# A change to a kernel

A Trainium2 kernel in Tile for eight cores. Each change is traced through the code before it is run; then its result is given, and at the end why.

## The inputs

From the reference program:

~~~python
kernel_name = 'mk_macaron_d1_jaxref_r8_5de910'
_drawn_inputs = setup_float32
def setup_float32(seed: int=0):
    np.random.seed(seed)
    _w = jnp.asarray
    def _L0_attn_setup():
        import jax, jax.numpy as jnp
        import numpy as np
        BATCH, SEQ, D_MODEL, STATE_DIM = (8, 256, 128, 128)
        def _cayley_circulant_eigenvalues(a_params, n):
            half_n = n // 2
            a_full = jnp.zeros((n,), dtype=a_params.dtype)
            a_full = a_full.at[1:half_n].set(a_params[:half_n - 1])
            a_full = a_full.at[half_n + 1:].set(-a_params[:half_n - 1][::-1])
            omega = jnp.fft.fft(a_full).imag
            w2 = omega * omega
            denom = 1.0 + w2
            return ((1.0 - w2) / denom + 1j * (-2.0 * omega / denom)).astype(jnp.complex64)
        key = jax.random.key(0)
        k1, k2, k3, k4 = jax.random.split(key, 4)
        u = jax.random.normal(k1, (BATCH, SEQ, D_MODEL), dtype=jnp.float32)
        a_params = jax.random.normal(k2, (STATE_DIM // 2,), dtype=jnp.float32) * 0.1
        B_w = jax.random.normal(k3, (STATE_DIM, D_MODEL), dtype=jnp.float32) / np.sqrt(D_MODEL).astype(np.float32)
        C_w = jax.random.normal(k4, (D_MODEL, STATE_DIM), dtype=jnp.float32) / np.sqrt(STATE_DIM).astype(np.float32)
        D = jnp.zeros((D_MODEL,), dtype=jnp.float32)
        return {'u': u, 'a_params': a_params, 'B_w': B_w, 'C_w': C_w, 'D': D}
    _L0_attn_in = _L0_attn_setup()
    def _L0_ffn_setup():
        import jax, jax.numpy as jnp
        import numpy as np
        B, S, D = (4, 256, 128)
        E = 8
        F = 512
        T = B * S
        CAP = 160
        key = jax.random.key(0)
        k1, k2, k3, k4 = jax.random.split(key, 4)
        inputs = jax.random.normal(k1, (B, S, D), dtype=jnp.float32)
        gate_w = jax.random.normal(k2, (D, E), dtype=jnp.float32) / np.sqrt(D)
        w1 = jax.random.normal(k3, (E, D, F), dtype=jnp.float32) / np.sqrt(D)
        w2 = jax.random.normal(k4, (E, F, D), dtype=jnp.float32) / np.sqrt(F)
        return {'inputs': inputs, 'gate_w': gate_w, 'w1': w1, 'w2': w2}
    _L0_ffn_in = _L0_ffn_setup()
    _d = {'L0_attn_u': _L0_attn_in['u'], 'L0_attn_a_params': _L0_attn_in['a_params'], 'L0_attn_B_w': _L0_attn_in['B_w'], 'L0_attn_C_w': _L0_attn_in['C_w'], 'L0_attn_D': _L0_attn_in['D'], 'L0_ffn_gate_w': _L0_ffn_in['gate_w'], 'L0_ffn_w1': _L0_ffn_in['w1'], 'L0_ffn_w2': _L0_ffn_in['w2']}
    _x0 = _d['L0_attn_u']
    _d['L0_attn_u'] = jax.random.normal(jax.random.fold_in(jax.random.key(0), 1), (8, 512, 128), dtype=_x0.dtype)
    del _x0
    return _d
def setup_float32(seed=0):
    import zlib
    import numpy as np
    out = dict(_drawn_inputs(seed))
    spreads = {'L0_attn_D': (0.0, 0.8)}
    factors = {}
    for name, (base, spread) in spreads.items():
        noise = np.random.default_rng([zlib.crc32(name.encode()), seed]).standard_normal(out[name].shape)
        drawn = base * np.exp(spread * noise) if base else spread * noise
        out[name] = jnp.asarray(drawn.astype(out[name].dtype))
    for name, factor in factors.items():
        out[name] = (out[name] * factor).astype(out[name].dtype)
    return out
def setup_inputs():
    return {k: jnp.asarray(v).astype(jnp.bfloat16) for k, v in setup_float32(0).items()}
~~~

## The kernel

This version passes the check below.

~~~python
from contextlib import ExitStack
import ml_dtypes
import numpy as np
import concourse.bass as bass
from concourse import mybir
BF = mybir.dt.bfloat16
F32 = mybir.dt.float32
F16 = mybir.dt.float16
ALU = mybir.AluOpType
AF = mybir.ActivationFunctionType
AX = mybir.AxisListType
CAP = 160
NE = 8
def input_shard_spec():
    m = ("core_a", "core_b", "hbm")
    return {
        "L0_attn_u": (m, None, None),
        "L0_ffn_w1": (m, None, None),
        "L0_ffn_w2": (m, None, None),
    }
def _consts():
    i = np.arange(128)
    ident = np.eye(128)
    cen = np.eye(128) - 1.0 / 128
    ones = np.ones((128, 128))
    a1 = ones - ident
    a2 = -(i[:, None] > i[None, :]).astype(np.float64)
    us = (i[:, None] < i[None, :]).astype(np.float64)
    slot = np.repeat(np.arange(1, CAP + 1), 2)[None, :].repeat(128, 0)
    bf = np.concatenate([ident, cen, ones, a1, a2, us, slot], 1)
    tri = np.zeros((128, 4, 4, 128))
    for c1 in range(4):
        for c in range(4):
            tri[:, c1, c, :] = (4 * i[:, None] + c1) <= (4 * i[None, :] + c)
    bf = np.concatenate([bf, tri.reshape(128, -1)], 1).astype(ml_dtypes.bfloat16)
    n = i[:, None]
    k = np.arange(64)[None, :]
    ang = 2 * np.pi * ((n * k) % 128) / 128
    qre = np.cos(ang)
    qim = -np.sin(ang)
    qim[:, 0] = 1.0 - 2.0 * (i % 2)
    q1 = np.concatenate([qre, qim], 1)
    q2 = np.concatenate([qim, -qre], 1)
    pre = 2.0 / 128 * np.cos(ang)
    pre[:, 0] = 1.0 / 128
    pim = -2.0 / 128 * np.sin(ang)
    pim[:, 0] = (1.0 - 2.0 * (i % 2)) / 128
    p1 = np.concatenate([pre, pim], 1)
    p2 = np.concatenate([pim, -pre], 1)
    ssin = np.zeros((128, 128))
    nn = np.arange(1, 64)[:, None]
    s = -2.0 * np.sin(2 * np.pi * ((nn * k) % 128) / 128)
    ssin[0:63, :] = np.concatenate([s, s], 1)
    gs = np.zeros((128, 10))
    for e in range(8):
        gs[:, e] = CAP * e + i
    for g in range(2):
        gs[:, 8 + g] = CAP * (i // 16) + 128 + 16 * g + i % 16
    w8 = np.tile(8.0 - np.arange(8), 4)[None, :].repeat(128, 0)
    f = np.concatenate([q1, q2, p1, p2, ssin, gs, w8], 1).astype(np.float32)
    pt = np.zeros((8, 128, 80), np.float32)
    for r in range(8):
        pt[r, :, 0] = 8 - r
        pref = (np.arange(8) < r).astype(np.float32)
        pt[r, :, 8:72] = np.repeat(pref, 8)[None, :]
    return bf, f, pt
class K:
    pass
def kernel(tc, ins, outs):
    nc = tc.nc
    V, A, G, PE = nc.vector, nc.scalar, nc.gpsimd, nc.tensor
    bfc, fc, pt = _consts()
    d_bf = nc.inline_tensor(bfc, name="c_bf")
    d_f = nc.inline_tensor(fc, name="c_f")
    d_pt = nc.inline_tensor(pt, name="c_pt")
    out = outs[0]
    with ExitStack() as es:
        pool = es.enter_context(tc.sbuf_pool(name="sb", bufs=1))
        pp = es.enter_context(tc.psum_pool(name="ps", bufs=8))
        def T(shape, dt, name):
            return pool.tile(shape, dt, name=name)
        def PS(dt=F32):
            return pp.tile([128, 512] if dt == F32 else [128, 1024], dt, name="ps", tag="ps")
        A.preload_act_table_set("natural_log_exp_and_others")
        x0 = T([128, 4, 128], BF, "x0")
        nc.sync.dma_start(out=x0[:], in_=ins["L0_attn_u"][0, :, :].rearrange("(p c) f -> p c f", c=4))
        cb = T([128, bfc.shape[1]], BF, "cb")
        nc.scalar.dma_start(out=cb[:, 0:768 + 320], in_=d_bf[:, 0:768 + 320])
        gate = T([128, 8], BF, "gate")
        nc.sync.dma_start(out=gate[:], in_=ins["L0_ffn_gate_w"][:, :])
        pid = nc.sync.partition_id()
        ptt = T([128, 80], F32, "ptt")
        w1r = T([128, 512], BF, "w1r")
        nc.scalar.dma_start(out=w1r[:], in_=ins["L0_ffn_w1"][0, :, :])
        cf = T([128, fc.shape[1]], F32, "cf")
        nc.scalar.dma_start(out=cf[:], in_=d_f[:, :])
        nc.sync.dma_start(out=ptt[:].unsqueeze(1), in_=d_pt[bass.ds(pid, 1), :, :].rearrange("a p f -> p a f"))
        w2 = T([128, 4, 128], BF, "w2")
        nc.sync.dma_start(out=w2[:], in_=ins["L0_ffn_w2"][0, :, :].rearrange("(a p) d -> p a d", p=128))
        bw = T([128, 128], BF, "bw")
        nc.scalar.dma_start(out=bw[:], in_=ins["L0_attn_B_w"][:, :])
        cw = T([128, 128], BF, "cw")
        nc.sync.dma_start(out=cw[:], in_=ins["L0_attn_C_w"][:, :])
        ap_ = T([64, 1], BF, "ap_")
        nc.sync.dma_start(out=ap_[:], in_=ins["L0_attn_a_params"][:].rearrange("(p a) -> p a", a=1))
        dv = T([128, 1], BF, "dv")
        nc.sync.dma_start(out=dv[:], in_=ins["L0_attn_D"][:].rearrange("(p a) -> p a", a=1))
        nc.scalar.dma_start(out=cb[:, 768 + 320:], in_=d_bf[:, 768 + 320:])
        ident = cb[:, 0:128]
        cen = cb[:, 128:256]
        ones = cb[:, 256:384]
        a1 = cb[:, 384:512]
        a2 = cb[:, 512:640]
        us = cb[:, 640:768]
        slot = cb[:, 768:768 + 320].rearrange("p (s b) -> p s b", b=2)
        tri = cb[:, 768 + 320:].rearrange("p (c t) -> p c t", c=4)
        q12 = cf[:, 0:256]
        p1 = cf[:, 256:384]
        p2 = cf[:, 384:512]
        ssin = cf[:, 512:640]
        gs = cf[:, 640:650]
        w8 = cf[:, 650:682].rearrange("p (c e) -> p c e", c=4)
        eid8 = ptt[:, 0:1]
        pref = ptt[:, 8:72].rearrange("p (r e) -> p r e", r=8)
        eps = T([128, 1], F32, "eps")
        V.memset(eps[:], 1e-5)
        zero32 = T([128, 32], F32, "zero32")
        V.memset(zero32[:], 0.0)
        ident16 = T([128, 128], F16, "ident16")
        V.tensor_copy(ident16[:], ident)
        ones16 = T([128, 128], F16, "ones16")
        V.memset(ones16[:], 1.0)
        B = {}
        for s in (0, 1):
            B["m", s] = T([128, 8, 12], BF, f"mall{s}")
            B["x", s] = T([128, 8, 512], BF, f"xall{s}")
            B["ya", s] = T([128, 8, 128], BF, f"ya{s}")
            B["yb", s] = T([128, 2, 128], BF, f"yb{s}")
        fin = T([128, 8, 512], BF, "fin")
        cc = es.enter_context(
            tc.collective(
                replica_groups=[list(range(8))],
                shared_outs=[t[:] for t in B.values()] + [fin[:]],
                sems=7,
            )
        )
        pg = PS()
        PE.matmul(pg[:, 0:8], lhsT=cen, rhs=gate[:], start=True, stop=True)
        ghi = T([128, 8], BF, "ghi")
        glo = T([128, 8], BF, "glo")
        V.tensor_copy(ghi[:], pg[:, 0:8])
        V.tensor_tensor(glo[:], pg[:, 0:8], ghi[:], op=ALU.subtract)
        w1c = T([128, 512], BF, "w1c")
        def prep_w1():
            p = PS()
            PE.matmul(p[:], lhsT=cen, rhs=w1r[:], start=True, stop=True)
            A.copy(w1c[:], p[:])
        S = K()
        def prep_ssm_mats():
            bsum = T([128, 1], F32, "bsum")
            V.tensor_reduce(bsum[:], bw[:], axis=AX.X, op=ALU.add)
            V.tensor_scalar(bsum[:], bsum[:], 1.0 / 128, None, op0=ALU.mult)
            bc = T([128, 128], F32, "bc")
            V.tensor_scalar(bc[:], bw[:], bsum[:], None, op0=ALU.subtract)
            p = PS()
            PE.matmul(p[:, 0:256], lhsT=bc[:], rhs=q12, start=True, stop=True)
            S.rhs = T([128, 384], BF, "vrhs")
            A.copy(S.rhs[:, 0:256], p[:, 0:256])
            dd = T([128, 128], BF, "dd")
            dvf = T([128, 1], F32, "dvf")
            V.tensor_copy(dvf[:], dv[:])
            V.tensor_scalar(dd[:], ident, dvf[:], None, op0=ALU.mult)
            p = PS()
            PE.matmul(p[:, 0:128], lhsT=cen, rhs=dd[:], start=True, stop=True)
            A.copy(S.rhs[:, 256:384], p[:, 0:128])
            pt_ = PS(BF)
            PE.transpose(pt_[:, 0:128], cw[:], ident)
            cwT = T([128, 128], F32, "cwT")
            A.copy(cwT[:], pt_[:, 0:128])
            p = PS()
            PE.matmul(p[:, 0:128], lhsT=p1, rhs=cwT[:], start=True, stop=True)
            PE.matmul(p[:, 128:256], lhsT=p2, rhs=cwT[:], start=True, stop=True)
            S.m12 = T([128, 2, 128], BF, "m12")
            A.copy(S.m12[:].rearrange("p a b -> p (a b)"), p[:, 0:256])
        def prep_tables():
            apf = T([64, 1], F32, "apf")
            V.tensor_copy(apf[:], ap_[:])
            p = PS()
            PE.matmul(p[:, 0:1], lhsT=ssin[0:64, :], rhs=apf[:], start=True, stop=True)
            om = T([128, 6], F32, "om")
            V.tensor_copy(om[:, 0:1], p[:, 0:1])
            V.tensor_tensor(om[:, 1:2], om[:, 0:1], om[:, 0:1], op=ALU.mult)
            V.tensor_scalar(om[:, 2:3], om[:, 1:2], 1.0, None, op0=ALU.add)
            V.reciprocal(om[:, 3:4], om[:, 2:3])
            V.tensor_scalar(om[:, 4:5], om[:, 1:2], -1.0, 1.0, op0=ALU.mult, op1=ALU.add)
            E = T([128, 2, 516], F32, "E")
            V.memset(E[:, 0, 0:1], 1.0)
            V.memset(E[:, 1, 0:1], 0.0)
            V.tensor_tensor(E[:, 0, 1:2], om[:, 4:5], om[:, 3:4], op=ALU.mult)
            V.tensor_scalar(E[:, 1, 1:2], om[:, 0:1], om[:, 3:4], -2.0, op0=ALU.mult, op1=ALU.mult)
            tmp = T([128, 2, 256], F32, "etmp")
            m = 1
            while m < 512:
                w = min(m, 512 - m)
                cm, sm = E[:, 0, m:m + 1], E[:, 1, m:m + 1]
                V.tensor_scalar(tmp[:, :, 0:w], E[:, :, 1:1 + w], cm, None, op0=ALU.mult)
                V.scalar_tensor_tensor(E[:, 0, m + 1:m + 1 + w], E[:, 1, 1:1 + w], sm, tmp[:, 0, 0:w],
                                       op0=ALU.mult, op1=ALU.subtract, reverse1=True)
                V.scalar_tensor_tensor(E[:, 1, m + 1:m + 1 + w], E[:, 0, 1:1 + w], sm, tmp[:, 1, 0:w],
                                       op0=ALU.mult, op1=ALU.add)
                m *= 2
            S.tabT = T([128, 2, 4, 128], BF, "tabT")
            for a in range(2):
                A.copy(S.tabT[:, a, :, :], E[:, a, 0:512].rearrange("n (p c) -> n c p", c=4))
            S.tab = T([128, 4, 2, 128], BF, "tab")
            for a in range(2):
                q = PS(BF)
                for c in range(4):
                    PE.transpose(q[:, 128 * c:128 * c + 128], S.tabT[:, a, c, :], ident)
                A.copy(S.tab[:, :, a, :], q[:, 0:512].rearrange("p (c n) -> p c n", c=4))
        def transposed(x, tag):
            q = PS(BF)
            for c in range(4):
                PE.transpose(q[:, 128 * c:128 * c + 128], x[:, c, :], ident)
            xT = T([128, 4, 128], BF, f"xT{tag}")
            V.tensor_copy(xT[:, 0:2, :], q[:, 0:256].rearrange("p (c n) -> p c n", c=2))
            A.copy(xT[:, 2:4, :], q[:, 256:512].rearrange("p (c n) -> p c n", c=2))
            return xT
        def moe(x, s, x_out):
            xall, mall, ya, yb = B["x", s], B["m", s], B["ya", s], B["yb", s]
            inc = cc.remote_dma_broadcast_einops(
                xall[:], x[:].rearrange("p c d -> p (c d)"), remote_sem=cc.sems[3 * s], repeat="R p f -> S p R f")
            cc.wait_inc(cc.sems[3 * s], inc, acquire=[xall[:]])
            xT = transposed(x, f"m{s}")
            pl = PS()
            for c in range(4):
                o = pl[:, 8 * c:8 * c + 8]
                PE.matmul(o, lhsT=xT[:, c, :], rhs=ghi[:], start=True, stop=False)
                PE.matmul(o, lhsT=xT[:, c, :], rhs=glo[:], start=False, stop=True)
            l = pl[:, 0:32].rearrange("p (c e) -> p c e", c=4)
            mx = T([128, 4], F32, f"mx{s}")
            V.tensor_reduce(mx[:], l, axis=AX.X, op=ALU.max)
            bc8 = lambda a: a.unsqueeze(2).to_broadcast([128, 4, 8])
            eq = T([128, 4, 8], F32, f"eq{s}")
            V.tensor_tensor(eq[:], l, bc8(mx[:]), op=ALU.is_equal)
            V.tensor_tensor(eq[:], eq[:], w8, op=ALU.mult)
            pay = T([128, 12], BF, f"pay{s}")
            V.tensor_reduce(pay[:, 0:4], eq[:], axis=AX.X, op=ALU.max)
            mask = T([128, 4, 8], BF, f"mask{s}")
            V.tensor_tensor(mask[:], w8, bc8(pay[:, 0:4]), op=ALU.is_equal)
            with nc.allow_low_precision("small exact counts"):
                V.tensor_reduce(pay[:, 4:12], mask[:].rearrange("p c e -> p e c"), axis=AX.X, op=ALU.add)
            inc = cc.remote_dma_broadcast_einops(
                mall[:], pay[:], remote_sem=cc.sems[3 * s + 1], repeat="R p f -> S p R f")
            cc.wait_inc(cc.sems[3 * s + 1], inc, acquire=[mall[:]])
            m = T([128, 8, 4], BF, f"mem{s}")
            V.tensor_scalar(m[:], mall[:, :, 0:4], eid8, None, op0=ALU.is_equal)
            cs = T([128, 32], BF, f"cs{s}")
            mf = m[:].rearrange("p r c -> p (r c)")
            V.tensor_tensor_scan(cs[:], mf, zero32[:], 0.0, op0=ALU.add, op1=ALU.add)
            cs3 = cs[:].rearrange("p (r c) -> p r c", c=4)
            pz = PS()
            PE.matmul(pz[:, 0:8], lhsT=a1, rhs=cs3[:, :, 3], start=True, stop=False)
            for c in range(4):
                PE.matmul(pz[:, 0:8], lhsT=a2, rhs=m[:, :, c], start=False, stop=c == 3)
            sl = T([128, 8, 4], BF, f"sl{s}")
            V.tensor_tensor(sl[:], cs3, pz[:, 0:8].unsqueeze(2).to_broadcast([128, 8, 4]), op=ALU.add)
            slm = T([128, 16, 2], BF, f"slm{s}")
            V.tensor_tensor(slm[:].rearrange("p a b -> p (a b)"), sl[:].rearrange("p r c -> p (r c)"), mf, op=ALU.mult)
            oh = T([128, 16, CAP, 2], BF, f"oh{s}")
            px = PS()
            for g in range(4):
                V.tensor_tensor(
                    oh[:, 4 * g:4 * g + 4],
                    slot.unsqueeze(1).to_broadcast([128, 4, CAP, 2]),
                    slm[:, 4 * g:4 * g + 4, :].unsqueeze(2).to_broadcast([128, 4, CAP, 2]),
                    op=ALU.is_equal)
                for j in range(8 * g, 8 * g + 8):
                    PE.matmul(px[:, 0:CAP], lhsT=xall[:, j // 4, 128 * (j % 4):128 * (j % 4) + 128],
                              rhs=oh[:, j // 2, :, j % 2], start=j == 0, stop=j == 31)
            xe = T([128, CAP], BF, f"xe{s}")
            V.tensor_copy(xe[:], px[:, 0:CAP])
            h = T([128, 4, CAP], BF, f"h{s}")
            for a in range(2):
                ph = PS()
                for b in range(2):
                    f = 2 * a + b
                    PE.matmul(ph[:, b * CAP:(b + 1) * CAP], lhsT=w1c[:, 128 * f:128 * f + 128], rhs=xe[:],
                              start=True, stop=True)
                src = ph[:, 0:2 * CAP].rearrange("p (b s) -> p b s", b=2)
                if a == 0:
                    A.activation(h[:, 0:2, :], src, AF.Relu)
                else:
                    V.tensor_scalar(h[:, 2:4, :], src, 0.0, None, op0=ALU.max)
            py = PS()
            py2 = PS()
            for f in range(4):
                PE.matmul(py[:, 0:128], lhsT=h[:, f, 0:128], rhs=w2[:, f, :], start=f == 0, stop=f == 3)
            for g in range(2):
                for f in range(4):
                    PE.matmul(py2[0:16, 128 * g:128 * g + 128], lhsT=h[:, f, 128 + 16 * g:144 + 16 * g],
                              rhs=w2[:, f, :], start=f == 0, stop=f == 3)
            y1 = T([128, 128], BF, f"y1{s}")
            A.copy(y1[:], py[:, 0:128])
            y2 = T([16, 256], BF, f"y2{s}")
            V.tensor_copy(y2[:], py2[0:16, 0:256])
            i1 = cc.remote_dma_broadcast_einops(
                ya[:], y1[:], remote_sem=cc.sems[3 * s + 2], repeat="R p f -> S p R f")
            i2 = cc.remote_dma_broadcast_einops(
                yb[:].rearrange("p g d -> p (g d)"), y2[:], remote_sem=cc.sems[3 * s + 2], repeat="R p f -> S (R p) f")
            cc.wait_inc(cc.sems[3 * s + 2], i1 + i2, acquire=[ya[:], yb[:]])
            cm = T([128, 8, 8], BF, f"cm{s}")
            V.tensor_tensor(cm[:], mall[:, :, 4:12], pref, op=ALU.mult)
            po = PS()
            po_ = po[:, 0:32].rearrange("p (c e) -> p c e", c=4)
            b4 = lambda a: a.unsqueeze(1).to_broadcast([128, 4, 8])
            PE.matmul(po_, lhsT=us, rhs=b4(pay[:, 4:12]), start=True, stop=False)
            for r in range(7):
                PE.matmul(po_, lhsT=ones, rhs=b4(cm[:, r, :]), start=False, stop=False)
            for c in range(4):
                PE.matmul(po_[:, c:, :], lhsT=ident, rhs=mask[:, c, :].unsqueeze(1).to_broadcast([128, 4 - c, 8]),
                          start=False, stop=c == 3)
            t8 = T([128, 4, 8], F32, f"t8{s}")
            V.tensor_tensor(t8[:], po_, mask[:], op=ALU.mult)
            ps_ = T([128, 4], F32, f"pos{s}")
            V.tensor_reduce(ps_[:], t8[:], axis=AX.X, op=ALU.add)
            keep = T([128, 4], F32, f"keep{s}")
            V.tensor_scalar(keep[:], ps_[:], float(CAP), None, op0=ALU.is_le)
            gsl = T([128, 4], F32, f"gsl{s}")
            V.tensor_scalar(gsl[:], pay[:, 0:4], -float(CAP), 8.0 * CAP, op0=ALU.mult, op1=ALU.add)
            V.tensor_tensor(gsl[:], gsl[:], ps_[:], op=ALU.add)
            V.tensor_tensor(gsl[:], gsl[:], keep[:], op=ALU.mult)
            g16 = T([128, 4], F16, f"g16{s}")
            V.tensor_scalar(g16[:], gsl[:], -1.0, None, op0=ALU.add)
            dg = T([128, 4, 128], F16, f"dg{s}")
            V.tensor_tensor(dg[:], ident16[:].unsqueeze(1).to_broadcast([128, 4, 128]),
                            g16[:].unsqueeze(2).to_broadcast([128, 4, 128]), op=ALU.mult)
            pb = PS()
            PE.matmul(pb[:], lhsT=ones16[:], rhs=dg[:].rearrange("p c t -> p (c t)"), start=True, stop=True)
            gb = T([128, 512], F16, f"gb{s}")
            A.copy(gb[:], pb[:])
            st = T([128, 10, 512], BF, f"st{s}")
            for k in range(10):
                V.tensor_scalar(st[:, k, :], gb[:], gs[:, k:k + 1], None, op0=ALU.is_equal)
            pv = PS()
            var = T([128, 4], F32, f"var{s}")
            sq = T([128, 128], F32, f"sq{s}")
            for c in range(4):
                PE.matmul(pv[:, 128 * c:128 * c + 128], lhsT=xT[:, c, :], rhs=cen, start=True, stop=True)
            for c in range(4):
                A.activation(sq[:], pv[:, 128 * c:128 * c + 128], AF.Square, accum_out=var[:, c:c + 1])
            rs = T([128, 4], F32, f"rs{s}")
            A.activation(rs[:], var[:], AF.Ln, scale=1.0 / 128, bias=eps[:])
            A.activation(rs[:], rs[:], AF.Exp, scale=-0.5)
            z = T([128, 4, 8], F32, f"z{s}")
            V.tensor_tensor(z[:], l, bc8(mx[:]), op=ALU.subtract)
            V.tensor_tensor(z[:], z[:], bc8(rs[:]), op=ALU.mult)
            A.activation(z[:], z[:], AF.Exp)
            w = T([128, 4], F32, f"w{s}")
            V.tensor_reduce(w[:], z[:], axis=AX.X, op=ALU.add)
            V.reciprocal(w[:], w[:])
            V.tensor_tensor(w[:], w[:], rs[:], op=ALU.mult)
            V.scalar_tensor_tensor(w[:], keep[:], 0.5, w[:], op0=ALU.mult, op1=ALU.mult)
            for c in range(4):
                pc = PS()
                for k in range(10):
                    rhs = ya[:, k, :] if k < 8 else yb[:, k - 8, :]
                    PE.matmul(pc[:, 0:128], lhsT=st[:, k, 128 * c:128 * c + 128], rhs=rhs, start=k == 0, stop=k == 9)
                V.scalar_tensor_tensor(x_out[:, c, :], pc[:, 0:128], w[:, c:c + 1], x[:, c, :], op0=ALU.mult, op1=ALU.add)
        def ssm(x, x_out):
            xT = transposed(x, "ssm")
            stt = T([128, 4, 6], F32, "bst")
            mv = T([128, 4, 2], F32, "mv")
            for c in range(4):
                V.bn_stats(stt[:, c, :], x[:, c, :])
            for c in range(4):
                V.bn_aggr(mv[:, c, :], stt[:, c, :])
            rs = T([128, 4], F32, "rss")
            A.activation(rs[:], mv[:, :, 1], AF.Ln, bias=eps[:])
            A.activation(rs[:], rs[:], AF.Exp, scale=-0.5)
            pr = T([128, 4, 256], BF, "prod")
            pre = T([128, 4, 128], F32, "pre")
            pg_ = PS()
            pvs = []
            for c in range(4):
                pv = PS()
                PE.matmul(pv[:, 0:384], lhsT=xT[:, c, :], rhs=S.rhs[:], start=True, stop=True)
                pvs.append(pv)
                V.scalar_tensor_tensor(pr[:, c, :], pv[:, 0:256], rs[:, c:c + 1],
                                       S.tab[:, c, :, :].rearrange("p a n -> p (a n)"), op0=ALU.mult, op1=ALU.mult)
                for a in range(2):
                    PE.matmul(pg_[:], lhsT=pr[:, c, 128 * a:128 * a + 128], rhs=tri[:, c, :],
                              start=c == 0 and a == 0, stop=c == 3 and a == 1)
                A.activation(pre[:, c, :], pv[:, 256:384], AF.Copy, scale=rs[:, c:c + 1])
            G.tensor_tensor(pre[:], pre[:], x[:], op=ALU.add)
            hh = T([128, 2, 4, 128], BF, "hh")
            py = PS()
            pg4 = pg_[:].rearrange("n (c p) -> n c p", c=4)
            for half in range(2):
                hs = slice(2 * half, 2 * half + 2)
                for a in range(2):
                    V.tensor_tensor(hh[:, a, hs, :], pg4[:, hs, :], S.tabT[:, a, hs, :], op=ALU.mult)
            for c in range(4):
                for a in range(2):
                    PE.matmul(py[:, 128 * c:128 * c + 128], lhsT=hh[:, a, c, :], rhs=S.m12[:, a, :],
                              start=a == 0, stop=a == 1)
            V.tensor_tensor(x_out[:].rearrange("p c d -> p (c d)"), py[:], pre[:].rearrange("p c d -> p (c d)"), op=ALU.add)
        prep_w1()
        prep_ssm_mats()
        x1 = T([128, 4, 128], BF, "x1")
        moe(x0, 0, x1)
        prep_tables()
        x2 = T([128, 4, 128], BF, "x2")
        ssm(x1, x2)
        x3 = T([128, 4, 128], BF, "x3")
        moe(x2, 1, x3)
        inc = cc.remote_dma_broadcast_einops(
            fin[:], x3[:].rearrange("p c d -> p (c d)"), remote_sem=cc.sems[6], repeat="R p f -> S p R f")
        cc.wait_inc(cc.sems[6], inc, acquire=[fin[:]])
        nc.sync.dma_start(out=out.rearrange("r (p c) f -> p r (c f)", c=4), in_=fin[:])
~~~

## The check

Each version is built for the chip and then run in the instruction-level simulator with its race detector on. The run must end, and the outputs must be finite and agree with the reference within bounds. A version can fail by a data race, a semaphore race, a deadlock, NaN or inf, wrong values, a read of memory that it has not written, or a refusal by the build. The simulator fills memory that was never written with NaN and refuses most reads of bytes that still belong to an earlier tile. Tile gives a tile its slot at its first write; tiles of one tag take their slots in the order in which the code first writes them, while other ready work may be reordered; a deadlock over slots is found when the kernel is built.

## Change 1, to the kernel above

~~~diff
--- before.py
+++ after.py
@@ -27,7 +27,10 @@
     a2 = -(i[:, None] > i[None, :]).astype(np.float64)
     us = (i[:, None] < i[None, :]).astype(np.float64)
     slot = np.repeat(np.arange(1, CAP + 1), 2)[None, :].repeat(128, 0)
-    bf = np.concatenate([ident, cen, ones, a1, a2, us, slot], 1)
+    slot1 = np.arange(1, CAP + 1)[None, :].repeat(128, 0)
+    neg = np.full((128, 8), -8192.0)
+    off = (CAP * np.arange(8))[None, :].repeat(128, 0)
+    bf = np.concatenate([ident, cen, ones, a1, a2, us, slot, slot1, neg, off], 1)
     tri = np.zeros((128, 4, 4, 128))
     for c1 in range(4):
         for c in range(4):
@@ -57,7 +60,7 @@
     for g in range(2):
         gs[:, 8 + g] = CAP * (i // 16) + 128 + 16 * g + i % 16
     w8 = np.tile(8.0 - np.arange(8), 4)[None, :].repeat(128, 0)
-    f = np.concatenate([q1, q2, p1, p2, ssin, gs, w8], 1).astype(np.float32)
+    f = np.concatenate([ssin, gs + 1, w8, q1, q2, p1, p2], 1).astype(np.float32)
     pt = np.zeros((8, 128, 80), np.float32)
     for r in range(8):
         pt[r, :, 0] = 8 - r
@@ -82,30 +85,27 @@
         def PS(dt=F32):
             return pp.tile([128, 512] if dt == F32 else [128, 1024], dt, name="ps", tag="ps")
         A.preload_act_table_set("natural_log_exp_and_others")
+        NB = 768 + 320 + 160 + 16
         x0 = T([128, 4, 128], BF, "x0")
         nc.sync.dma_start(out=x0[:], in_=ins["L0_attn_u"][0, :, :].rearrange("(p c) f -> p c f", c=4))
         cb = T([128, bfc.shape[1]], BF, "cb")
-        nc.scalar.dma_start(out=cb[:, 0:768 + 320], in_=d_bf[:, 0:768 + 320])
+        nc.scalar.dma_start(out=cb[:, 0:NB], in_=d_bf[:, 0:NB])
         gate = T([128, 8], BF, "gate")
         nc.sync.dma_start(out=gate[:], in_=ins["L0_ffn_gate_w"][:, :])
+        cf = T([128, fc.shape[1]], F32, "cf")
+        nc.scalar.dma_start(out=cf[:, 0:170], in_=d_f[:, 0:170])
+        ap_ = T([64, 1], BF, "ap_")
+        nc.sync.dma_start(out=ap_[:], in_=ins["L0_attn_a_params"][:].rearrange("(p a) -> p a", a=1))
         pid = nc.sync.partition_id()
         ptt = T([128, 80], F32, "ptt")
+        nc.sync.dma_start(out=ptt[:].unsqueeze(1), in_=d_pt[bass.ds(pid, 1), :, :].rearrange("a p f -> p a f"))
         w1r = T([128, 512], BF, "w1r")
         nc.scalar.dma_start(out=w1r[:], in_=ins["L0_ffn_w1"][0, :, :])
-        cf = T([128, fc.shape[1]], F32, "cf")
-        nc.scalar.dma_start(out=cf[:], in_=d_f[:, :])
-        nc.sync.dma_start(out=ptt[:].unsqueeze(1), in_=d_pt[bass.ds(pid, 1), :, :].rearrange("a p f -> p a f"))
         w2 = T([128, 4, 128], BF, "w2")
         nc.sync.dma_start(out=w2[:], in_=ins["L0_ffn_w2"][0, :, :].rearrange("(a p) d -> p a d", p=128))
         bw = T([128, 128], BF, "bw")
-        nc.scalar.dma_start(out=bw[:], in_=ins["L0_attn_B_w"][:, :])
         cw = T([128, 128], BF, "cw")
-        nc.sync.dma_start(out=cw[:], in_=ins["L0_attn_C_w"][:, :])
-        ap_ = T([64, 1], BF, "ap_")
-        nc.sync.dma_start(out=ap_[:], in_=ins["L0_attn_a_params"][:].rearrange("(p a) -> p a", a=1))
         dv = T([128, 1], BF, "dv")
-        nc.sync.dma_start(out=dv[:], in_=ins["L0_attn_D"][:].rearrange("(p a) -> p a", a=1))
-        nc.scalar.dma_start(out=cb[:, 768 + 320:], in_=d_bf[:, 768 + 320:])
         ident = cb[:, 0:128]
         cen = cb[:, 128:256]
         ones = cb[:, 256:384]
@@ -113,26 +113,35 @@
         a2 = cb[:, 512:640]
         us = cb[:, 640:768]
         slot = cb[:, 768:768 + 320].rearrange("p (s b) -> p s b", b=2)
-        tri = cb[:, 768 + 320:].rearrange("p (c t) -> p c t", c=4)
-        q12 = cf[:, 0:256]
-        p1 = cf[:, 256:384]
-        p2 = cf[:, 384:512]
-        ssin = cf[:, 512:640]
-        gs = cf[:, 640:650]
-        w8 = cf[:, 650:682].rearrange("p (c e) -> p c e", c=4)
+        slot1 = cb[:, 1088:1248]
+        neg = cb[:, 1248:1256]
+        off = cb[:, 1256:1264]
+        tri = cb[:, NB:].rearrange("p (c t) -> p c t", c=4)
+        ssin = cf[:, 0:128]
+        gs = cf[:, 128:138]
+        w8 = cf[:, 138:170].rearrange("p (c e) -> p c e", c=4)
+        q12 = cf[:, 170:426]
+        p1 = cf[:, 426:554]
+        p2 = cf[:, 554:682]
         eid8 = ptt[:, 0:1]
         pref = ptt[:, 8:72].rearrange("p (r e) -> p r e", r=8)
         eps = T([128, 1], F32, "eps")
         V.memset(eps[:], 1e-5)
+        one = T([128, 1], F32, "one")
+        V.memset(one[:], 1.0)
         zero32 = T([128, 32], F32, "zero32")
         V.memset(zero32[:], 0.0)
         ident16 = T([128, 128], F16, "ident16")
-        V.tensor_copy(ident16[:], ident)
-        ones16 = T([128, 128], F16, "ones16")
-        V.memset(ones16[:], 1.0)
+        def late_loads():
+            nc.scalar.dma_start(out=bw[:], in_=ins["L0_attn_B_w"][:, :])
+            nc.sync.dma_start(out=cw[:], in_=ins["L0_attn_C_w"][:, :])
+            nc.sync.dma_start(out=dv[:], in_=ins["L0_attn_D"][:].rearrange("(p a) -> p a", a=1))
+            nc.scalar.dma_start(out=cf[:, 170:], in_=d_f[:, 170:])
+            nc.sync.dma_start(out=cb[:, NB:], in_=d_bf[:, NB:])
         B = {}
         for s in (0, 1):
-            B["m", s] = T([128, 8, 12], BF, f"mall{s}")
+            B["m", s] = T([128, 8, 4], BF, f"mall{s}")
+            B["c", s] = T([128, 8, 8], BF, f"call{s}")
             B["x", s] = T([128, 8, 512], BF, f"xall{s}")
             B["ya", s] = T([128, 8, 128], BF, f"ya{s}")
             B["yb", s] = T([128, 2, 128], BF, f"yb{s}")
@@ -141,7 +150,7 @@
             tc.collective(
                 replica_groups=[list(range(8))],
                 shared_outs=[t[:] for t in B.values()] + [fin[:]],
-                sems=7,
+                sems=9,
             )
         )
         pg = PS()
@@ -219,18 +228,24 @@
                     PE.transpose(q[:, 128 * c:128 * c + 128], S.tabT[:, a, c, :], ident)
                 A.copy(S.tab[:, :, a, :], q[:, 0:512].rearrange("p (c n) -> p c n", c=4))
         def transposed(x, tag):
-            q = PS(BF)
-            for c in range(4):
-                PE.transpose(q[:, 128 * c:128 * c + 128], x[:, c, :], ident)
             xT = T([128, 4, 128], BF, f"xT{tag}")
-            V.tensor_copy(xT[:, 0:2, :], q[:, 0:256].rearrange("p (c n) -> p c n", c=2))
-            A.copy(xT[:, 2:4, :], q[:, 256:512].rearrange("p (c n) -> p c n", c=2))
+            for a in range(2):
+                q = PS(BF)
+                for c in range(2):
+                    PE.transpose(q[:, 128 * c:128 * c + 128], x[:, 2 * a + c, :], ident)
+                src = q[:, 0:256].rearrange("p (c n) -> p c n", c=2)
+                if a == 0:
+                    V.tensor_copy(xT[:, 0:2, :], src)
+                else:
+                    A.copy(xT[:, 2:4, :], src)
             return xT
-        def moe(x, s, x_out):
+        def moe(x, s, x_out, hook=lambda: None, hook2=lambda: None):
             xall, mall, ya, yb = B["x", s], B["m", s], B["ya", s], B["yb", s]
+            call = B["c", s]
+            s0 = 4 * s
             inc = cc.remote_dma_broadcast_einops(
-                xall[:], x[:].rearrange("p c d -> p (c d)"), remote_sem=cc.sems[3 * s], repeat="R p f -> S p R f")
-            cc.wait_inc(cc.sems[3 * s], inc, acquire=[xall[:]])
+                xall[:], x[:].rearrange("p c d -> p (c d)"), remote_sem=cc.sems[s0], repeat="R p f -> S p R f")
+            cc.wait_inc(cc.sems[s0], inc, acquire=[xall[:]])
             xT = transposed(x, f"m{s}")
             pl = PS()
             for c in range(4):
@@ -244,42 +259,60 @@
             eq = T([128, 4, 8], F32, f"eq{s}")
             V.tensor_tensor(eq[:], l, bc8(mx[:]), op=ALU.is_equal)
             V.tensor_tensor(eq[:], eq[:], w8, op=ALU.mult)
-            pay = T([128, 12], BF, f"pay{s}")
-            V.tensor_reduce(pay[:, 0:4], eq[:], axis=AX.X, op=ALU.max)
+            me = T([128, 4], BF, f"me{s}")
+            V.tensor_reduce(me[:], eq[:], axis=AX.X, op=ALU.max)
+            inc = cc.remote_dma_broadcast_einops(
+                mall[:], me[:], remote_sem=cc.sems[s0 + 1], repeat="R p f -> S p R f")
+            cc.wait_inc(cc.sems[s0 + 1], inc, acquire=[mall[:]])
             mask = T([128, 4, 8], BF, f"mask{s}")
-            V.tensor_tensor(mask[:], w8, bc8(pay[:, 0:4]), op=ALU.is_equal)
+            V.tensor_tensor(mask[:], w8, bc8(me[:]), op=ALU.is_equal)
+            cnt = T([128, 8], BF, f"cnt{s}")
             with nc.allow_low_precision("small exact counts"):
-                V.tensor_reduce(pay[:, 4:12], mask[:].rearrange("p c e -> p e c"), axis=AX.X, op=ALU.add)
+                V.tensor_reduce(cnt[:], mask[:].rearrange("p c e -> p e c"), axis=AX.X, op=ALU.add)
             inc = cc.remote_dma_broadcast_einops(
-                mall[:], pay[:], remote_sem=cc.sems[3 * s + 1], repeat="R p f -> S p R f")
-            cc.wait_inc(cc.sems[3 * s + 1], inc, acquire=[mall[:]])
+                call[:], cnt[:], remote_sem=cc.sems[s0 + 2], repeat="R p f -> S p R f")
+            cc.wait_inc(cc.sems[s0 + 2], inc, acquire=[call[:]])
+            hook()
             m = T([128, 8, 4], BF, f"mem{s}")
-            V.tensor_scalar(m[:], mall[:, :, 0:4], eid8, None, op0=ALU.is_equal)
+            V.tensor_scalar(m[:], mall[:], eid8, None, op0=ALU.is_equal)
             cs = T([128, 32], BF, f"cs{s}")
             mf = m[:].rearrange("p r c -> p (r c)")
             V.tensor_tensor_scan(cs[:], mf, zero32[:], 0.0, op0=ALU.add, op1=ALU.add)
             cs3 = cs[:].rearrange("p (r c) -> p r c", c=4)
             pz = PS()
-            PE.matmul(pz[:, 0:8], lhsT=a1, rhs=cs3[:, :, 3], start=True, stop=False)
-            for c in range(4):
-                PE.matmul(pz[:, 0:8], lhsT=a2, rhs=m[:, :, c], start=False, stop=c == 3)
-            sl = T([128, 8, 4], BF, f"sl{s}")
-            V.tensor_tensor(sl[:], cs3, pz[:, 0:8].unsqueeze(2).to_broadcast([128, 8, 4]), op=ALU.add)
-            slm = T([128, 16, 2], BF, f"slm{s}")
-            V.tensor_tensor(slm[:].rearrange("p a b -> p (a b)"), sl[:].rearrange("p r c -> p (r c)"), mf, op=ALU.mult)
-            oh = T([128, 16, CAP, 2], BF, f"oh{s}")
+            for c in range(4):
+                PE.matmul(pz[:, 0:8], lhsT=a2, rhs=m[:, :, c], start=c == 0, stop=False)
+            PE.matmul(pz[:, 0:8], lhsT=ident, rhs=neg, start=False, stop=False)
+            PE.matmul(pz[:, 0:8], lhsT=a1, rhs=cs3[:, :, 3], start=False, stop=True)
+            u = T([128, 32], F32, f"u{s}")
+            V.scalar_tensor_tensor(u[:], mf, 8192.0, cs[:], op0=ALU.mult, op1=ALU.add)
+            sl = T([128, 16, 2], BF, f"sl{s}")
+            V.tensor_tensor(sl[:].rearrange("p a b -> p (a b)").rearrange("p (r c) -> p r c", c=4),
+                            u[:].rearrange("p (r c) -> p r c", c=4),
+                            pz[:, 0:8].unsqueeze(2).to_broadcast([128, 8, 4]), op=ALU.add)
+            oh = [T([128, n, CAP, 2], BF, f"oh{s}_{i}") for i, n in enumerate((2, 3, 3, 3, 2, 3))]
+            oha = oh[5]
             px = PS()
-            for g in range(4):
-                V.tensor_tensor(
-                    oh[:, 4 * g:4 * g + 4],
-                    slot.unsqueeze(1).to_broadcast([128, 4, CAP, 2]),
-                    slm[:, 4 * g:4 * g + 4, :].unsqueeze(2).to_broadcast([128, 4, CAP, 2]),
+            starts = (0, 2, 5, 8, 11)
+            for i, (eng, g0) in enumerate(zip((V, V, V, V, G), starts)):
+                n = oh[i].shape[1]
+                eng.tensor_tensor(
+                    oh[i][:],
+                    slot.unsqueeze(1).to_broadcast([128, n, CAP, 2]),
+                    sl[:, g0:g0 + n, :].unsqueeze(2).to_broadcast([128, n, CAP, 2]),
                     op=ALU.is_equal)
-                for j in range(8 * g, 8 * g + 8):
-                    PE.matmul(px[:, 0:CAP], lhsT=xall[:, j // 4, 128 * (j % 4):128 * (j % 4) + 128],
-                              rhs=oh[:, j // 2, :, j % 2], start=j == 0, stop=j == 31)
+            d2 = T([128, 3, CAP, 2], BF, f"d2{s}")
+            for j in range(6):
+                o = d2[:, j // 2, :, j % 2]
+                A.activation(o, slot1, AF.Square, scale=-1.0, bias=sl[:, 13 + j // 2, j % 2:j % 2 + 1])
+                A.activation(oha[:, j // 2, :, j % 2], o, AF.Relu, scale=-1.0, bias=one[:])
+            order = [(i, j) for i in (0, 1, 5, 2, 4, 3) for j in range(2 * oh[i].shape[1])]
+            for q, (i, jj) in enumerate(order):
+                j = (starts[i] if i < 5 else 13) * 2 + jj
+                PE.matmul(px[:, 0:CAP], lhsT=xall[:, j // 4, 128 * (j % 4):128 * (j % 4) + 128],
+                          rhs=oh[i][:, jj // 2, :, jj % 2], start=q == 0, stop=q == 31)
             xe = T([128, CAP], BF, f"xe{s}")
-            V.tensor_copy(xe[:], px[:, 0:CAP])
+            A.copy(xe[:], px[:, 0:CAP])
             h = T([128, 4, CAP], BF, f"h{s}")
             for a in range(2):
                 ph = PS()
@@ -296,52 +329,48 @@
             py2 = PS()
             for f in range(4):
                 PE.matmul(py[:, 0:128], lhsT=h[:, f, 0:128], rhs=w2[:, f, :], start=f == 0, stop=f == 3)
-            for g in range(2):
-                for f in range(4):
-                    PE.matmul(py2[0:16, 128 * g:128 * g + 128], lhsT=h[:, f, 128 + 16 * g:144 + 16 * g],
-                              rhs=w2[:, f, :], start=f == 0, stop=f == 3)
+            for f in range(4):
+                PE.matmul(py2[0:32, 0:128], lhsT=h[:, f, 128:160], rhs=w2[:, f, :], start=f == 0, stop=f == 3)
             y1 = T([128, 128], BF, f"y1{s}")
             A.copy(y1[:], py[:, 0:128])
-            y2 = T([16, 256], BF, f"y2{s}")
-            V.tensor_copy(y2[:], py2[0:16, 0:256])
+            y2 = T([32, 128], BF, f"y2{s}")
+            V.tensor_copy(y2[:], py2[0:32, 0:128])
             i1 = cc.remote_dma_broadcast_einops(
-                ya[:], y1[:], remote_sem=cc.sems[3 * s + 2], repeat="R p f -> S p R f")
+                ya[:], y1[:], remote_sem=cc.sems[s0 + 3], repeat="R p f -> S p R f")
             i2 = cc.remote_dma_broadcast_einops(
-                yb[:].rearrange("p g d -> p (g d)"), y2[:], remote_sem=cc.sems[3 * s + 2], repeat="R p f -> S (R p) f")
-            cc.wait_inc(cc.sems[3 * s + 2], i1 + i2, acquire=[ya[:], yb[:]])
+                yb[:], y2[:], remote_sem=cc.sems[s0 + 3], repeat="R (g p) f -> S (R p) g f", sizes={"p": 16})
+            cc.wait_inc(cc.sems[s0 + 3], i1 + i2, acquire=[ya[:], yb[:]])
             cm = T([128, 8, 8], BF, f"cm{s}")
-            V.tensor_tensor(cm[:], mall[:, :, 4:12], pref, op=ALU.mult)
+            V.tensor_tensor(cm[:], call[:], pref, op=ALU.mult)
             po = PS()
-            po_ = po[:, 0:32].rearrange("p (c e) -> p c e", c=4)
             b4 = lambda a: a.unsqueeze(1).to_broadcast([128, 4, 8])
-            PE.matmul(po_, lhsT=us, rhs=b4(pay[:, 4:12]), start=True, stop=False)
-            for r in range(7):
-                PE.matmul(po_, lhsT=ones, rhs=b4(cm[:, r, :]), start=False, stop=False)
-            for c in range(4):
-                PE.matmul(po_[:, c:, :], lhsT=ident, rhs=mask[:, c, :].unsqueeze(1).to_broadcast([128, 4 - c, 8]),
-                          start=False, stop=c == 3)
+            pos = [po[:, 32 * i:32 * i + 32].rearrange("p (c e) -> p c e", c=4) for i in range(2)]
+            for i in range(2):
+                o = pos[i]
+                PE.matmul(o, lhsT=us, rhs=b4(cnt[:]), start=True, stop=False)
+                for c in range(4):
+                    PE.matmul(o[:, c:, :], lhsT=ident, rhs=mask[:, c, :].unsqueeze(1).to_broadcast([128, 4 - c, 8]),
+                              start=False, stop=False)
+                if i:
+                    PE.matmul(o, lhsT=ident, rhs=b4(off), start=False, stop=False)
+                for r in range(7):
+                    PE.matmul(o, lhsT=ones, rhs=b4(cm[:, r, :]), start=False, stop=r == 6)
+            km = T([128, 4, 8], BF, f"km{s}")
+            V.scalar_tensor_tensor(km[:], pos[0], float(CAP), mask[:], op0=ALU.is_le, op1=ALU.mult)
             t8 = T([128, 4, 8], F32, f"t8{s}")
-            V.tensor_tensor(t8[:], po_, mask[:], op=ALU.mult)
-            ps_ = T([128, 4], F32, f"pos{s}")
-            V.tensor_reduce(ps_[:], t8[:], axis=AX.X, op=ALU.add)
-            keep = T([128, 4], F32, f"keep{s}")
-            V.tensor_scalar(keep[:], ps_[:], float(CAP), None, op0=ALU.is_le)
-            gsl = T([128, 4], F32, f"gsl{s}")
-            V.tensor_scalar(gsl[:], pay[:, 0:4], -float(CAP), 8.0 * CAP, op0=ALU.mult, op1=ALU.add)
-            V.tensor_tensor(gsl[:], gsl[:], ps_[:], op=ALU.add)
-            V.tensor_tensor(gsl[:], gsl[:], keep[:], op=ALU.mult)
+            V.tensor_tensor(t8[:], pos[1], km[:], op=ALU.mult)
             g16 = T([128, 4], F16, f"g16{s}")
-            V.tensor_scalar(g16[:], gsl[:], -1.0, None, op0=ALU.add)
-            dg = T([128, 4, 128], F16, f"dg{s}")
-            V.tensor_tensor(dg[:], ident16[:].unsqueeze(1).to_broadcast([128, 4, 128]),
-                            g16[:].unsqueeze(2).to_broadcast([128, 4, 128]), op=ALU.mult)
+            with nc.allow_low_precision("exact integers"):
+                V.tensor_reduce(g16[:], t8[:], axis=AX.X, op=ALU.add)
             pb = PS()
-            PE.matmul(pb[:], lhsT=ones16[:], rhs=dg[:].rearrange("p c t -> p (c t)"), start=True, stop=True)
+            for c in range(4):
+                PE.matmul(pb[:, 128 * c:128 * c + 128], lhsT=g16[:, c:c + 1].to_broadcast([128, 128]), rhs=ident16[:],
+                          start=True, stop=True)
             gb = T([128, 512], F16, f"gb{s}")
             A.copy(gb[:], pb[:])
-            st = T([128, 10, 512], BF, f"st{s}")
+            st = [T([128, 512], BF, f"st{s}_{k}") for k in range(10)]
             for k in range(10):
-                V.tensor_scalar(st[:, k, :], gb[:], gs[:, k:k + 1], None, op0=ALU.is_equal)
+                V.tensor_scalar(st[k][:], gb[:], gs[:, k:k + 1], None, op0=ALU.is_equal)
             pv = PS()
             var = T([128, 4], F32, f"var{s}")
             sq = T([128, 128], F32, f"sq{s}")
@@ -352,69 +381,76 @@
             rs = T([128, 4], F32, f"rs{s}")
             A.activation(rs[:], var[:], AF.Ln, scale=1.0 / 128, bias=eps[:])
             A.activation(rs[:], rs[:], AF.Exp, scale=-0.5)
-            z = T([128, 4, 8], F32, f"z{s}")
-            V.tensor_tensor(z[:], l, bc8(mx[:]), op=ALU.subtract)
-            V.tensor_tensor(z[:], z[:], bc8(rs[:]), op=ALU.mult)
-            A.activation(z[:], z[:], AF.Exp)
+            nb = T([128, 4], F32, f"nb{s}")
+            V.scalar_tensor_tensor(nb[:], mx[:], -1.0, rs[:], op0=ALU.mult, op1=ALU.mult)
             w = T([128, 4], F32, f"w{s}")
-            V.tensor_reduce(w[:], z[:], axis=AX.X, op=ALU.add)
+            z = T([128, 8], F32, f"z{s}")
+            for c in range(4):
+                A.activation(z[:], pl[:, 8 * c:8 * c + 8], AF.Exp, scale=rs[:, c:c + 1], bias=nb[:, c:c + 1],
+                             accum_out=w[:, c:c + 1])
             V.reciprocal(w[:], w[:])
-            V.tensor_tensor(w[:], w[:], rs[:], op=ALU.mult)
-            V.scalar_tensor_tensor(w[:], keep[:], 0.5, w[:], op0=ALU.mult, op1=ALU.mult)
+            V.scalar_tensor_tensor(w[:], w[:], 0.5, rs[:], op0=ALU.mult, op1=ALU.mult)
+            hook2()
             for c in range(4):
                 pc = PS()
                 for k in range(10):
                     rhs = ya[:, k, :] if k < 8 else yb[:, k - 8, :]
-                    PE.matmul(pc[:, 0:128], lhsT=st[:, k, 128 * c:128 * c + 128], rhs=rhs, start=k == 0, stop=k == 9)
-                V.scalar_tensor_tensor(x_out[:, c, :], pc[:, 0:128], w[:, c:c + 1], x[:, c, :], op0=ALU.mult, op1=ALU.add)
+                    PE.matmul(pc[:, 0:128], lhsT=st[k][:, 128 * c:128 * c + 128], rhs=rhs, start=k == 0, stop=k == 9)
+                V.scalar_tensor_tensor(x_out[c], pc[:, 0:128], w[:, c:c + 1], x[:, c, :], op0=ALU.mult, op1=ALU.add)
         def ssm(x, x_out):
-            xT = transposed(x, "ssm")
             stt = T([128, 4, 6], F32, "bst")
             mv = T([128, 4, 2], F32, "mv")
-            for c in range(4):
-                V.bn_stats(stt[:, c, :], x[:, c, :])
-            for c in range(4):
+            rs = T([128, 4], F32, "rss")
+            pre = [T([128, 128], F32, f"pre{c}") for c in range(4)]
+            pg_ = PS()
+            for c in range(4):
+                q = PS(BF)
+                PE.transpose(q[:, 0:128], x[c], ident)
+                xT = T([128, 128], BF, f"xTs{c}")
+                A.copy(xT[:], q[:, 0:128])
+                V.bn_stats(stt[:, c, :], x[c])
                 V.bn_aggr(mv[:, c, :], stt[:, c, :])
-            rs = T([128, 4], F32, "rss")
-            A.activation(rs[:], mv[:, :, 1], AF.Ln, bias=eps[:])
-            A.activation(rs[:], rs[:], AF.Exp, scale=-0.5)
-            pr = T([128, 4, 256], BF, "prod")
-            pre = T([128, 4, 128], F32, "pre")
-            pg_ = PS()
-            pvs = []
-            for c in range(4):
+                A.activation(rs[:, c:c + 1], mv[:, c, 1:2], AF.Ln, bias=eps[:])
+                A.activation(rs[:, c:c + 1], rs[:, c:c + 1], AF.Exp, scale=-0.5)
                 pv = PS()
-                PE.matmul(pv[:, 0:384], lhsT=xT[:, c, :], rhs=S.rhs[:], start=True, stop=True)
-                pvs.append(pv)
-                V.scalar_tensor_tensor(pr[:, c, :], pv[:, 0:256], rs[:, c:c + 1],
+                PE.matmul(pv[:, 0:384], lhsT=xT[:], rhs=S.rhs[:], start=True, stop=True)
+                pr = T([128, 256], BF, f"prod{c}")
+                V.scalar_tensor_tensor(pr[:], pv[:, 0:256], rs[:, c:c + 1],
                                        S.tab[:, c, :, :].rearrange("p a n -> p (a n)"), op0=ALU.mult, op1=ALU.mult)
                 for a in range(2):
-                    PE.matmul(pg_[:], lhsT=pr[:, c, 128 * a:128 * a + 128], rhs=tri[:, c, :],
+                    PE.matmul(pg_[:], lhsT=pr[:, 128 * a:128 * a + 128], rhs=tri[:, c, :],
                               start=c == 0 and a == 0, stop=c == 3 and a == 1)
-                A.activation(pre[:, c, :], pv[:, 256:384], AF.Copy, scale=rs[:, c:c + 1])
-            G.tensor_tensor(pre[:], pre[:], x[:], op=ALU.add)
-            hh = T([128, 2, 4, 128], BF, "hh")
-            py = PS()
+                A.activation(pre[c][:], pv[:, 256:384], AF.Copy, scale=rs[:, c:c + 1])
+                G.tensor_tensor(pre[c][:], pre[c][:], x[c], op=ALU.add)
+            hh = [[T([128, 2, 128], BF, f"hh{a}{b}") for b in range(2)] for a in range(2)]
             pg4 = pg_[:].rearrange("n (c p) -> n c p", c=4)
             for half in range(2):
                 hs = slice(2 * half, 2 * half + 2)
                 for a in range(2):
-                    V.tensor_tensor(hh[:, a, hs, :], pg4[:, hs, :], S.tabT[:, a, hs, :], op=ALU.mult)
-            for c in range(4):
-                for a in range(2):
-                    PE.matmul(py[:, 128 * c:128 * c + 128], lhsT=hh[:, a, c, :], rhs=S.m12[:, a, :],
-                              start=a == 0, stop=a == 1)
-            V.tensor_tensor(x_out[:].rearrange("p c d -> p (c d)"), py[:], pre[:].rearrange("p c d -> p (c d)"), op=ALU.add)
-        prep_w1()
-        prep_ssm_mats()
-        x1 = T([128, 4, 128], BF, "x1")
-        moe(x0, 0, x1)
-        prep_tables()
+                    V.tensor_tensor(hh[half][a][:], pg4[:, hs, :], S.tabT[:, a, hs, :], op=ALU.mult)
+                for cc_ in range(2):
+                    c = 2 * half + cc_
+                    py = PS()
+                    for a in range(2):
+                        PE.matmul(py[:, 0:128], lhsT=hh[half][a][:, cc_, :], rhs=S.m12[:, a, :],
+                                  start=a == 0, stop=a == 1)
+                    V.tensor_tensor(x_out[:, c, :], py[:, 0:128], pre[c][:], op=ALU.add)
+        x1 = [T([128, 128], BF, f"x1_{c}") for c in range(4)]
+        def hook0():
+            late_loads()
+            prep_tables()
+        def hook1():
+            V.tensor_copy(ident16[:], ident)
+            prep_w1()
+        def hook2():
+            prep_ssm_mats()
+        hook1()
+        moe(x0, 0, [t[:] for t in x1], hook0, hook2)
         x2 = T([128, 4, 128], BF, "x2")
-        ssm(x1, x2)
+        ssm([t[:] for t in x1], x2)
         x3 = T([128, 4, 128], BF, "x3")
-        moe(x2, 1, x3)
+        moe(x2, 1, [x3[:, c, :] for c in range(4)])
         inc = cc.remote_dma_broadcast_einops(
-            fin[:], x3[:].rearrange("p c d -> p (c d)"), remote_sem=cc.sems[6], repeat="R p f -> S p R f")
-        cc.wait_inc(cc.sems[6], inc, acquire=[fin[:]])
+            fin[:], x3[:].rearrange("p c d -> p (c d)"), remote_sem=cc.sems[8], repeat="R p f -> S p R f")
+        cc.wait_inc(cc.sems[8], inc, acquire=[fin[:]])
         nc.sync.dma_start(out=out.rearrange("r (p c) f -> p r (c f)", c=4), in_=fin[:])
~~~

### Trace

1. Hunks in order.
   - `_consts`: bf gains slot1, neg and off; f is reordered and holds `gs + 1`.
   - Loads: split at `NB` and column 170; bw, cw, dv and the two tails go to `late_loads`.
   - Views are re-sliced; `one` is added, `ones16` removed.
   - `mall` shrinks to [128,8,4], `call` [128,8,8] is new, sems go 7 to 9.
   - `transposed` uses two PSUM tiles.
   - `moe`: two broadcasts replace one; hooks; pz carries -8192; `oh` is six tiles across V, G and A; y2 is [32,128]; po holds two groups; `pb` uses a broadcast lhsT; st is ten tiles; the softmax moves to A.
   - `ssm`: per-column tiles. Tail: new call order, `cc.sems[8]`.

2. Do the constant offsets match the views? bf: six blocks end at 768, slot at 1088, slot1 at 1248, neg at 1256, off at 1264, and `NB` = 768+320+160+16 = 1264, where tri starts. f: ssin 0:128, gs to 138, w8 to 170, q1 and q2 to 426, p1 to 554, p2 to 682. Every slice agrees. In bf16, 160·7 = 1120 = 35·32 is exact, -8192 is exact, and slot1 stays at or below 160.

3. Is anything read before it is written? `hook1()` runs first: it writes `ident16` from the early part of cb, and `prep_w1` reads w1r and cen, both loaded. `prep_tables` runs in hook0 and reads ssin (in `cf[:, 0:170]`), ap_ and ident, all early loads. `prep_ssm_mats` runs in hook2 and needs bw, cw, dv, q12, p1 and p2; `late_loads()` is written earlier, in hook0. tri is first read in `ssm`, after `nc.sync.dma_start(out=cb[:, NB:], ...)`. The call for s=1 takes the empty hooks. The only reader of `ones16` was the old `pb` matmul, which is gone.

4. Semaphores. s0 = 0 uses 0, 1, 2, 3; s0 = 4 uses 4, 5, 6, 7; fin uses 8. `sems=9` covers them. Only index s0+3 takes two broadcasts, and its wait is for `i1 + i2`, the total, so neither can satisfy it alone. Each shared buffer is written once by the peers, as s picks its own set, and `call` is among the values of `B` in shared_outs. `mall` and `call` are each acquired before `m` and `cm` read them.

5. The slot arithmetic. A member: u = 8192 + cs, then pz adds -8192 plus the base, giving the old slot. A non-member: cs + base - 8192, with base at most 4096 tokens, so it is negative and never equals 1..160. Rounding `sl` to bf16 is exact up to 256, and larger slots cannot round down to 160. The pz group starts at `start=c == 0`, then neg, and ends with `stop=True` on a1: one group. u and pz add in fp32, and only pz is in PSUM.

6. The one-hot split. Widths 2,3,3,3,2,3 sum to 16; starts 0,2,5,8,11, with 13 for the last. First matmul: i=0, jj=0, j=0. Middle: i=5, jj=0, j=26, so xall[6], column block 2, and `oha[:, 0, :, 0]`, built from `sl[:, 13, 0]`, flat index 26. Last: i=3, jj=5, j=21, q=31, stop. All 32 appear once. On A, d2 is zero on a match and at least 1 otherwise; Relu(1 - d2) gives 1 or 0. A non-member squares to about 6.7e7, which bf16 holds. V and G write separate tiles; G touches only SBUF.

7. Is `bias=sl[...]`, a bf16 [128,1], legal on ScalarE? The Trainium skill's ScalarE table page says bias and scale may be per-partition SBUF pointers and that bf16 or fp32 operands work, but gives no explicit dtype rule for the bias. It stays a residual doubt with no contrary line.

8. Could the two groups in po spoil each other? Both lie in one bank, columns 0:32 and 32:64. Group 0 needs `cm`, which arrives late, while group 1's opening `us` matmul needs only cnt. If that went ahead, its start would clear the written bits of group 0, and the PSUM page of the Trainium skill says later partial sums would then overwrite. Tile, however, keeps two TensorE accesses of one bank within a tensor in queue order, so group 0 reaches its stop at r == 6 before i=1 starts. After that the clear touches bits only and the data of pos[0] stays. That closes it.

9. The gather index. pos[1] = position + 160e; the old form was 160·(8 - pay) + position with pay = 8 - e, the same number. km zeroes dropped tokens, so g16 is 0 for them and `gs + 1` is never below 1. The maximum is 1280, exact in fp16. Thus w needs no keep: a dropped token has an all-zero st column. tensor_reduce into fp16 is under `allow_low_precision`.

10. `lhsT=g16[:, c:c + 1].to_broadcast([128, 128])`: out[m,n] = sum over k of g16[k,c]·ident16[k,n] = g16[n,c], the old value. A column step of 0 lies in the -1,023 to 1,024 range the Trainium skill's TensorE page gives for fast weight load. Four one-shot groups fill disjoint columns of pb.

11. The y2 path. Partition 16g+p of py2 is slot 128+16g+p. The map `"R (g p) f -> S (R p) g f"` sends it to partition 16R+p, plane g; gs column 8+g expects 160·(i//16)+128+16g+i%16, plus 1. It matches, and every partition of yb is filled. The source splits the partition dimension; the DMA page of the Trainium skill warns that a non-leading dimension stepping partitions is mis-addressed. How the helper lowers `sizes` is not printed, so separate transfers per g cannot be confirmed. This remains the main unseen place.

12. Softmax: Exp(rs·l - rs·mx), as before, now with the sum in accum_out; rs and nb are fp32. `pl` therefore stays live until then. z is reused in order by A alone.

13. PSUM slots. During moe, pl holds one of 8; pz, px, ph twice, py, py2, po, pb and pv each finish without needing a later tile. The tiles of prep_tables (p, q, q) precede pz, but depend on nothing later in moe. Those of hook2 depend only on loads and constants. In ssm, pg_ is first written after the first q and pv and holds one slot; each column needs two more. No cycle appears.

14. ssm details. `pre[c]`, `pr`, `xT` and `hh[half][a]` have unique names. hh[half][a][:, cc_, :] pairs with c = 2·half + cc_, as before. rs and mv are written column by column before their reads. pg_ is read only after its stop at c=3, a=1. New SBUF bytes are small (d2 at 1,920 per layer).

15. Weighing: no fault follows from the printed lines. The riskiest new access is the yb broadcast from a split partition dimension, whose index map closes against gs column 8+g; next come the bf16 bias and the shared po bank, the latter closed by TensorE queue order. The forecast is a pass, with the doubt in the helper's lowering.

Verdict before the run: it passes the check (chance of passing: 73 in 100).

### Result

The version was refused by the build.

~~~text
AssertionError: tensor_tensor on nc.gpsimd: is_equal with in0 dt.bfloat16, in1 dt.bfloat16 and out dt.bfloat16 has no Pool-engine datapath: with a floating-point out the Pool engine runs only pow, or add, subtract and mult on floating-point inputs (neuron-cc: NCC_IBIR766 "the Pool engine only supports pow/add/subtract/mult for float TensorTensor", or NCC_IXCG966 / NCC_IXCG083 when in0 is a 32- or 64-bit integer); use nc.vector.tensor_tensor
~~~

## Trying a fix

The message says that `tensor_tensor` on `nc.gpsimd` has no datapath for `is_equal` with bf16 inputs and a bf16 output: with a floating-point output, Pool runs only pow, add, subtract and mult. The loop over `zip((V, V, V, V, G), starts)` gives its fifth entry, `oh[4]` with g0 = 11 and n = 2, to `G`, with `op=ALU.is_equal` on `slot` and `sl`, all three bf16. The change set this off; the earlier kernel compared on V only. Step 6 checked only the memory and the widths. A repair can give that piece an engine that can compare. V already runs the same call on the other four pieces, and the message names it, so the tiles, starts and the ScalarE share stay. The other `G` call, on `pre[c]`, is an add with a float32 output, an operation the message allows.

~~~diff
--- before.py
+++ after.py
@@ -295,5 +295,5 @@
             px = PS()
             starts = (0, 2, 5, 8, 11)
-            for i, (eng, g0) in enumerate(zip((V, V, V, V, G), starts)):
+            for i, (eng, g0) in enumerate(zip((V, V, V, V, V), starts)):
                 n = oh[i].shape[1]
                 eng.tensor_tensor(
~~~

All five `is_equal` pieces now run on V with the form and dtypes of the first four, so the refusal has no printed source left. No tile, count or semaphore changes. The refusal came early in the build, so later faults may be hidden: the bf16 `bias=sl[...]` on ScalarE, the `sizes={"p": 16}` broadcast into `yb`, and the order of the two groups in `po`. None is shown wrong by printed lines, so a pass is more likely than not. Chance of passing: 72 in 100.

The patched version passed the check.

The run confirms that moving `oh[4]` to V cures the fault for the check; the patched version was not run on a chip. It gives up Pool's share of the one-hot split; ScalarE keeps its share. Step 6 did not check "only the memory and the widths": it also traced the matmul order and ScalarE's values. No message shows that the refusal "came early in the build".

## Why change 1 failed

The deciding rule comes from the message: the build checks the op of a Pool `tensor_tensor` together with its dtypes, and a compare that writes a floating-point tile is outside the list. In the kernel before the change all four one-hot compares were `V.tensor_tensor`, and Pool's one `tensor_tensor` was the add on `pre`, which lies inside it.

On a chip. The build refuses this version, so no program exists and nothing reaches a chip.

The trace in hindsight. Step 6 went wrong. It closed the Pool compare with "V and G write separate tiles; G touches only SBUF", which tests the memory and overlap but never asks whether GPSIMD can run `is_equal` with a bf16 output. The printed code showed the place: the `G` in the tuple, `op=ALU.is_equal`, and the BF dtype of `slot`, `sl` and `oh`. Step 15 and the verdict inherit the omission: the Pool compare is not among the risks they weigh, and the forecast of a pass was wrong.

The two groups in `po` of step 8, and the doubts left in steps 7 and 11, the bf16 bias and the `yb` broadcast, stand unchanged in the patched version, so none of them stops this check.

To carry over. When a change moves an elementwise instruction from VectorE to the Pool engine, check its op together with its dtypes: by the message, a `tensor_tensor` there with a floating-point output runs only pow, or add, subtract and mult on floating-point inputs, so a compare such as `is_equal` is refused.
